# GRU, routed low-rank layer and top-2 mixture-of-experts feed-forward network

A Trainium2 kernel in raw Bass, and a series of changes to it. Each change is traced through the code, then its result is given.

The kernel first runs 64 GRU steps in laps while it prepares split fp16 weights, then loops over blocks in which the next 64 GRU steps run beside the feed-forward work of the block before. Each block has 12 head steps (routing, base and low-rank layer, grid sampling, gating) and four trips of 13 steps that stream two experts each through `up` and `down` tiles; the last block has no GRU left and runs as `last_blk` on the tensor engine. Most matmul operands are kept as a high and a low fp16 part, and most of their products are the sum of the three matmuls in `PARTS`. The tensor engine fills PSUM banks such as `pg`, `bank_up` and `bank_acc`, the scalar engine does the functions and most high parts, the vector engine most low parts and elementwise work, and the pool engine copies and the `y` tiles. Hand-written counting semaphores order the work, also between operations of one engine.

## The inputs

The reference program's inputs, by name, type and shape:

~~~text
x: float32 [4, 512, 512]
cond_2048: float32 [4, 512]
L0_cond_W_ih: float32 [512, 1536]
L0_cond_W_hh: float32 [512, 1536]
L0_cond_b_ih: float32 [1536]
L0_cond_b_hh: float32 [1536]
L0_ffn_weight: float32 [512, 512]
L0_ffn_lora_A: float32 [8, 16, 512]
L0_ffn_lora_B: float32 [8, 512, 16]
L0_ffn_router_w: float32 [8, 512]
L1_ffn_gate_w: float32 [8, 512]
L1_ffn_gate_b: float32 [8]
L1_ffn_w1: float32 [8, 1024, 512]
L1_ffn_b1: float32 [8, 1024]
L1_ffn_w2: float32 [8, 512, 512]
L1_ffn_b2: float32 [8, 512]
~~~

## The kernel

This version passes the check below. Parts that the changes do not touch are left out, as marked.

~~~python
import numpy as np
import concourse.bass as bass
from concourse import mybir
from contextlib import ExitStack
F32 = mybir.dt.float32
F16 = mybir.dt.float16
I32 = mybir.dt.int32
U32 = mybir.dt.uint32
ACT = mybir.ActivationFunctionType
ALU = mybir.AluOpType
B, T, D = 4, 512, 512
P = 128
K = D // P
TB = 64
NB = T // TB
N = B * TB
G3 = 3 * K
E = 8
RANK = 16
HALF = (K * 2 * D + K * D) // 2
HEAD = 12
ITERS = 4
STEPS = (TB - HEAD) // ITERS
CHUNK = 768
CONV = 2 * 2 * HALF // CHUNK
GIB = G3 * N
SPAN = 8
LAP = 2 * SPAN
LAPS = TB // LAP
assert LAPS * 4 == 2 * E and LAPS == B and 2 * LAPS == NB
TT = N // P
LORA_SCALE = 32.0 / RANK
AS, WS = 16.0, 64.0
PS = AS * WS
YS = AS / (PS * PS)
LEAD = 8
FREE = LEAD - 1
ORDER = [("up", 0), ("up", 1), ("down", 0), ("up", 2), ("down", 1), ("up", 3), ("down", 2),
         ("up", 4), ("down", 3), ("up", 5), ("down", 4), ("up", 6), ("down", 5), ("up", 7),
         ("down", 6), ("down", 7)]
EARLY = 3
BASE_CUT = (0, 0, 20, 36, 48)
PARTS = ((0, 0), (1, 0), (0, 1))
UP = [(half, k, w, a) for half in range(2) for k in range(K) for w, a in PARTS]
DOWN = [(h, w, a) for h in range(K) for w, a in PARTS]
LOW = [(t, k, w, a) for t in range(TT) for k in range(K) for w, a in PARTS]
GI = [(k, w, a) for k in range(K) for w, a in PARTS]
BASE = [(o, k, w, a) for o in range(K) for k in range(K) for w, a in PARTS]
SIZE = {"up": len(UP), "down": len(DOWN), "gi": len(GI)}
def pieces(order, slots):
    flat = [(kind, i, j) for kind, i in order for j in range(SIZE[kind])]
    return [flat[s * len(flat) // slots:(s + 1) * len(flat) // slots] for s in range(slots)]
def ended(slots, kind):
    return [[i for k, i, j in slot if k == kind and j == SIZE[kind] - 1] for slot in slots]
def adaln_ffn_kernel(nc, x, h0, grid, w_ih, w_hh, b_ih, b_hh, w_base, lora_a, lora_b, w_router,
                     w_gate, b_gate, w_moe, b1, b2, ident, sel_all, iota_e, iota_f, out):
    scratch = nc.dram_tensor("moe_split", (2 * E, P, 2, HALF), F16).ap()
    gates_in = nc.dram_tensor("gates_in", (NB, P, GIB), F32).ap()
    ctx = ExitStack()
    with ctx:
        def sb(name, shape, dt):
            return ctx.enter_context(nc.sbuf_tensor(name, shape, dt))
        def pb(name):
            return ctx.enter_context(nc.psum_tensor(name, [P, 512], F32))
        def sem(name):
            return ctx.enter_context(nc.semaphore(name))
# ... lines 67 to 156 left out
        S = {n: sem(n) for n in names}
# ... lines 158 to 165 left out
        TOP_CHAIN = 2 + 4 * TT
        GRU_CHAIN = 9
        GRID_CHAIN = 11 + 7 * K
        PAIR = pieces(ORDER, STEPS)
        UPS = ended(PAIR, "up")
        GIS = pieces([("gi", m) for m in range(G3)], SPAN)
        GI_ENDS = ended(GIS, "gi")
        def part_of(w, q):
            return w.rearrange("p (k n) -> p k n", k=K)[:, :, q * D:(q + 1) * D]
        def apart(engine):
            engine.sem_inc(passed[engine.engine], 1)
        @block.sync
        def _(sp):
            for q in range(3):
                sp.dma_start(part_of(wm32[0], q), part_of(w_ih, q)).then_inc(wih_in[q], 16)
                if q == 0:
                    sp.dma_start(xr[:, :, :], x[0]).then_inc(S["x_in"], 16)
                    for dst, src in ((bi[:, :], b_ih), (bh[:, :], b_hh), (h[:, :, :], h0),
                                     (b1s[:, :, :, :], b1), (b2f, b2),
                                     (bg16[:, :], b_gate.to_broadcast([P, E]))):
                        sp.dma_start(dst, src).then_inc(S["bias_in"], 16)
            for q in range(3):
                sp.dma_start(part_of(wm32[1], q), part_of(w_hh, q)).then_inc(whh_in[q], 16)
            for dst, src in ((idt[:, :], ident), (sela32[:, :, :], sel_all),
                             (iote[:, :], iota_e), (iotf[:, :], iota_f), (wr[:, :, :], w_router),
                             (wg[:, :, :], w_gate)):
                sp.dma_start(dst, src).then_inc(S["const_in"], 16)
            def at(i):
                return bass.ds(i, 1) if not isinstance(i, int) else slice(i, i + 1)
            def load_x(v):
                sp.wait_ge(S["x_split"], v)
                sp.dma_start(xr[:, :, :], x[at(v * (NB - 1) % NB)]).then_inc(S["x_in"], 16)
            def load_half(n, par):
                sp.dma_start(wm32[0][:, par * HALF:(par + 1) * HALF], w_moe[at(n)]).then_inc(stage_in[par], 16)
            load_x(1)
            sp.wait_ge(S["wih_split"], 3)
            load_half(0, 0)
            sp.wait_ge(S["whh_split"], 3)
            load_half(1, 1)
            load_x(2)
            sp.dma_start(g_in, grid[0:1].to_broadcast([P, D])).then_inc(S["grid_in"], 16)
            for dst, src in ((stage_l0[:, :], w_base), (st_la, lora_a), (st_lb, lora_b)):
                sp.dma_start(dst, src).then_inc(S["l0_in"], 16)
            def lap(it, more):
                for q in range(4):
                    v = it * 2 + (1 + q // 2)
                    if more and q % 2 == 0:
                        load_x(v + 2)
                    if more and q == 1:
                        sp.wait_ge(S["grid_chain"], it * GRID_CHAIN + 2)
                        sp.dma_start(g_in, grid[at(it + 1)].to_broadcast([P, D])).then_inc(S["grid_in"], 16)
                    n = it * 4 + q
                    sp.wait_ge(S["moe_lo"], (it * 4 + (q + 1)) * (HALF // CHUNK))
                    sp.dma_start(scratch[at(n)], wm[:, 1, q % 2]).then_inc(stored[q % 2], 16)
                    if more or q < 2:
                        load_half(it * 4 + (q + 2), q % 2)
                    if more:
                        sp.wait_ge(S["gi_done"], v * G3 + (q % 2 + 1) * (G3 // 2))
                        sl = slice((q % 2) * GIB // 2, (q % 2 + 1) * GIB // 2)
                        sp.dma_start(gates_in[at(v * (NB - 1) % NB), :, sl],
                                     gi[:, GIB + sl.start:GIB + sl.stop]).then_inc(gi_stored[q % 2], 16)
# ... lines 227 to 229 left out
            for par in range(2):
                sp.wait_ge(stored[par], 16 * E + 16)
                sp.wait_ge(gi_stored[par], 16 * (NB - 2) + 16)
            experts = scratch.rearrange("(e h) p l n -> e p h (l n)", h=2)
            def ffn_block(f, gi_next, x_next):
                if gi_next:
                    sp.wait_ge(S["h_ready"], f * TB + (TB + 1))
                    sp.dma_start(gi[:, bass.ds(f % 2 * GIB, GIB)],
                                 gates_in[at(f + 2)]).then_inc(S["gi_in"], 16)
                with sp.Fori(0, ITERS) as it:
                    for e in range(2):
                        sp.wait_ge(S["down_mm"], f * 32 + it * 8 + K * (e + 1))
                        sp.dma_start(wm[:, e].rearrange("p h l n -> p h (l n)"),
                                     experts[bass.ds(it * 2 + e, 1)]).then_inc(w_in[e], 16)
                if x_next:
                    sp.wait_ge(S["x1_done"], f * 2 + 2)
# ... lines 246 to 251 left out
            ffn_block(NB - 1, False, False)
            sp.wait_ge(S["out_stored"], 16 * NB + 16)
        @block.tensor
        def _(pe):
            mm = nc.tensor.matmul
            def gru(t, early=None):
                pe.wait_ge(S["h_ready"], t + 1)
                for g in (0, 2, 1):
                    if g == 1 and early:
                        early()
                    for j in range(K):
                        col = (g * K + j) * P
                        for k in range(K):
                            for w in range(2):
                                last = mm(pg[g][:, j], whh[:, w, k, col:col + P], hs[:, k],
                                          start=(k == 0 and w == 0), stop=(k == K - 1 and w == 1))
                    last.then_inc(S["gates_mm"], 1)
            def gi_piece(v, par, m, j):
                k, w, a = GI[j]
                if j == 0 and not (isinstance(v, int) and v * G3 + m < len(gi_bank)):
                    pe.wait_ge(S["gi_done"], v * G3 + (m + 1 - len(gi_bank)))
                i = mm(gi_bank[m % len(gi_bank)][:, 0:N], wih[:, w, k, m * P:(m + 1) * P],
                       xs[par][:, a, k],
                       start=(j == 0), stop=(j == len(GI) - 1))
                if j == len(GI) - 1:
                    i.then_inc(S["gi_mm"], 1)
            def up_piece(f, it, i, j):
                half, k, w, a = UP[j]
                e, tile = i // K, i % K
                if j == 0:
                    if tile == 0:
                        pe.wait_ge(w_in[e], (f * ITERS + it + 1) * 16)
                    if i == 0:
                        pe.wait_ge(S["sample_lo"], f + 2)
                    pe.wait_ge(S["act_done"], f * 32 + it * 8 + (i + FREE))
                at = k * 2 * D + half * D + tile * P
                r = mm(bank_up[i % 2][:, half * N:(half + 1) * N],
                       wm[:, e, at // HALF, w, at % HALF:at % HALF + P], hxs[:, a, k],
                       start=(k == 0 and w == 0 and a == 0), stop=(k == K - 1 and a == 1))
                if j == len(UP) - 1:
                    r.then_inc(S["up_mm"], 1)
            def down_piece(f, it, i, j):
                hh, w, a = DOWN[j]
                e, tile = i // K, i % K
                if j == 0:
                    pe.wait_ge(S["y_lo"], f * 32 + it * 8 + (i + 1 + LEAD))
                at = K * 2 * D + tile * D + hh * P
                r = mm(bank_acc[hh // 2][:, (hh % 2) * N:(hh % 2 + 1) * N],
                       wm[:, e, at // HALF, w, at % HALF:at % HALF + P], ys[:, i % 2, a],
                       start=False, stop=False, skip_group_check=True)
                if j == len(DOWN) - 1:
                    r.then_inc(S["down_mm"], 1)
            def base(f, first, last_):
                for o, k, w, a in BASE[first:last_]:
                    mm(bank_up[o // 2][:, (o % 2) * N:(o % 2 + 1) * N], wbase[:, w, k, o * P:(o + 1) * P], hxs[:, a, k],
                       start=(o % 2 == 0 and k == 0 and w == 0 and a == 0), stop=False, skip_group_check=True)
            def sample(first, last_):
                for l in range(first, last_):
                    for b in range(B):
                        dst = bank_acc[l // 2][:, (l % 2) * N + b * TB:(l % 2) * N + (b + 1) * TB]
                        for k in range(K):
                            for w, a in PARTS:
                                i = mm(dst, gm[:, w, b, k, l * P:(l + 1) * P], x1s[:, a, k, b * TB:(b + 1) * TB],
                                       start=(k == 0 and w == 0 and a == 0), stop=(k == K - 1 and a == 1))
                i.then_inc(S["sample_mm"], 1)
            def logits(w):
                for tt in range(TT):
                    for k in range(K):
                        i = mm(p_log[:, tt], hx[:, k, tt * P:(tt + 1) * P], w[:, k], start=(k == 0), stop=(k == K - 1))
                i.then_inc(S["router_mm"], 1)
            def head(s, f):
                if s == 0:
                    pe.wait_ge(S["h_hi"], f + 1)
                    pe.wait_ge(S["hx_copied"], f + 1)
                    logits(wr)
                if s == 1:
                    pe.wait_ge(S["h_lo"], f + 1)
                    for tt, k, w, a in LOW:
                        i = mm(bank_acc[0][:, tt * P:(tt + 1) * P], hxs[:, a, k, tt * P:(tt + 1) * P], wla[:, w, k],
                               start=(k == 0 and w == 0 and a == 0), stop=(k == K - 1 and a == 1))
                    i.then_inc(S["ax_mm"], 1)
                if s in (1, 2, 3, 4):
                    base(f, BASE_CUT[s - 1], BASE_CUT[s])
                if s == 3:
                    pe.wait_ge(S["axw_done"], f + 1)
                    for tt in range(TT):
                        i = mm(bank_acc[1][:, tt * P:(tt + 1) * P], axw[:, tt].rearrange("p e r -> p (e r)"), idt[:, :],
                               start=True, stop=True)
                    i.then_inc(S["axt_mm"], 1)
                if s == 4:
                    pe.wait_ge(S["ax_lo"], f + 1)
                    for o in range(K):
                        for w, a in PARTS:
                            i = mm(bank_up[o // 2][:, (o % 2) * N:(o % 2 + 1) * N], wlb[:, w, o * P:(o + 1) * P], axs[:, a],
                                   start=False, stop=(a == 1), skip_group_check=True)
                    i.then_inc(S["l0_mm"], 1)
                if s == 6:
                    pe.wait_ge(S["x1_lo"], f + 1)
                    sample(0, 2)
                if s == 7:
                    sample(2, 4)
                if s == 8:
                    pe.wait_ge(S["sample_done"], f * 2 + 2)
                    logits(wg)
                if s == 10:
                    pe.wait_ge(S["dense_w"], f * 2 + 2)
                    for tt in range(TT):
                        i = mm(p_wt[:, tt * P:(tt + 1) * P], tw[:, 2, tt], idt[:, :], start=True, stop=True)
                    i.then_inc(S["wt_mm"], 1)
                if s == 11:
                    pe.wait_ge(S["wt_lo"], f + 1)
                    for hh in range(K):
                        for w, a in PARTS:
                            mm(bank_acc[hh // 2][:, (hh % 2) * N:(hh % 2 + 1) * N], b2s[:, w, hh * P:(hh + 1) * P], wt[:, a],
                               start=(hh % 2 == 0 and w == 0 and a == 0), stop=False, skip_group_check=True)
            def weights_over_partitions(f, it):
                pe.wait_ge(S["wb_done"], f * ITERS + it + 1)
                for e in range(2):
                    for a in range(2):
                        i = mm(p_wb[:, e], sela[:, bass.ds(it * 2 + e, 1)] if not isinstance(it, int) else sela[:, it * 2 + e], wt[:, a], start=(a == 0), stop=(a == 1))
                i.then_inc(S["wb_mm"], 1)
            def lap(it, visits):
                for s in range(LAP):
                    c = s // SPAN
                    gru(it * LAP + s)
                    if c < visits:
                        if s % SPAN == 0:
                            pe.wait_ge(S["x_split"], it * 2 + (2 + c))
                        for _, m, j in GIS[s % SPAN]:
                            gi_piece(it * 2 + (1 + c), (1 + c) % 2, m, j)
            def blk(g):
                f = g - 1
                for s in range(HEAD):
                    gru(g * TB + s)
                    head(s, f)
                with pe.Fori(0, ITERS) as it:
                    def pieces_of(some):
                        for kind, i, j in some:
                            (up_piece if kind == "up" else down_piece)(f, it, i, j)
                    for s in range(STEPS):
                        gru(g * TB + it * STEPS + (HEAD + s), lambda: pieces_of(PAIR[s][:EARLY]))
                        if s == 0:
                            weights_over_partitions(f, it)
                        pieces_of(PAIR[s][EARLY:])
            def last_blk(f):
                def up(it, i):
                    for j in range(SIZE["up"]):
                        up_piece(f, it, i, j)
                def down(it, i):
                    for j in range(SIZE["down"]):
                        down_piece(f, it, i, j)
                def pair(it, more):
                    for i in range(2, 2 * K):
                        down(it, i - 2)
                        up(it, i)
                    down(it, 2 * K - 2)
                    if more:
                        weights_over_partitions(f, it + 1)
                        up(it + 1, 0)
                    down(it, 2 * K - 1)
                    if more:
                        up(it + 1, 1)
                for s in range(HEAD):
                    head(s, f)
                    if s >= HEAD - 2:
                        up(0, s - (HEAD - 2))
                weights_over_partitions(f, 0)
                with pe.Fori(0, ITERS - 1) as it:
                    pair(it, True)
                pair(ITERS - 1, False)
            pe.wait_ge(S["x_split"], 1)
            for m in range(G3):
                if m % K == 0:
                    pe.wait_ge(S["wih_split"], m // K + 1)
                for j in range(len(GI)):
                    gi_piece(0, 0, m, j)
            pe.wait_ge(S["whh_split"], 3)
            with pe.Fori(0, LAPS - 1) as it:
                lap(it, 2)
            lap(LAPS - 1, 1)
            pe.wait_ge(S["const_in"], 16 * 6)
            pe.wait_ge(S["l0_split"], 3)
            pe.wait_ge(S["grid_chain"], LAPS * GRID_CHAIN + 1)
            with pe.Fori(1, NB) as g:
                blk(g)
            last_blk(NB - 1)
        @block.scalar
        def _(act):
            def run(dst, src, func, **kw):
                return nc.scalar.activation(dst, src, func, **kw)
            def gru_r(t):
                act.wait_ge(S["r_pre"], t + 1)
                run(rg[:, :, :], pre[:, 0], ACT.Sigmoid, scale=1 / PS).then_inc(S["r_done"], 1)
            def gru_nz(t):
                act.wait_ge(S["n_pre"], t + 1)
                run(ng[:, :, :], na[:, :, :], ACT.Tanh, scale=1 / PS).then_inc(S["n_done"], 1)
                act.wait_ge(S["z_pre"], t + 1)
                run(zg[:, :, :], pre[:, 1], ACT.Sigmoid, scale=1 / PS).then_inc(S["z_done"], 1)
            def gi_out(v, m, half):
                act.wait_ge(S["gi_mm"], v * G3 + (m + 1))
                if half and m % (G3 // 2) == 0:
                    act.wait_ge(gi_stored[m // (G3 // 2)], v * 16)
                run(gi[:, half * GIB + m * N:half * GIB + (m + 1) * N], gi_bank[m % len(gi_bank)][:, 0:N],
                    ACT.Identity, bias=bi[:, m:m + 1]).then_inc(S["gi_done"], 1)
            def x_hi(v, par):
                act.wait_ge(S["x_in"], v * 16 + 16)
                if not (isinstance(v, int) and v < 2):
                    act.wait_ge(S["gi_mm"], v * G3 - G3)
                run(xs[par][:, 0], xr[:, :, :], ACT.Copy, scale=AS).then_inc(S["x_hi"], 1)
            def head_start(f):
                act.wait_ge(S["h_kept"], f * TB + (TB + 1))
                act.wait_ge(S["sample_lo"], f + 1)
                run(hx[:, 0:K // 2, :], hf_cols[:, 0:K // 2], ACT.Copy)
                act.wait_ge(S["down_mm"], f * 32 + LEAD)
                run(hxs[:, 0], hf_cols, ACT.Copy).then_inc(S["h_hi"], 1)
            def head_mid(s, f):
                if s == 5:
                    act.wait_ge(S["x1_done"], f * 2 + 2)
                    run(x1s[:, 0], x1[:, :, :], ACT.Copy, scale=AS).then_inc(S["x1_hi"], 1)
                if s == 9:
                    run(hxs[:, 0], hx[:, :, :], ACT.Copy).then_inc(S["sample_hi"], 1)
            def head_end(s, f):
                if s in (1, 8):
                    which = int(s == 8)
                    act.wait_ge(S["top_diff"], f * 2 + which + 1)
                    run(tpr[:, :, :], tdf[:, :, :], ACT.Sigmoid, scale=1 / AS).then_inc(S["top_prob"], 1)
                if s == 3:
                    act.wait_ge(S["axt_mm"], f + 1)
                    run(axs[:, 0], bank_acc[1][:, 0:N], ACT.Copy, scale=LORA_SCALE / WS).then_inc(S["ax_hi"], 1)
                if s in (6, 7):
                    q = s - 6
                    act.wait_ge(S["sample_mm"], f * 2 + (q + 1))
                    run(hx[:, 2 * q:2 * q + 2, :].rearrange("p k n -> p (k n)"), bank_acc[q][:, :], ACT.Copy,
                        scale=1 / WS).then_inc(S["sample_done"], 1)
                if s == 10:
                    act.wait_ge(S["wt_mm"], f + 1)
                    run(wt[:, 0], p_wt, ACT.Copy, scale=AS).then_inc(S["wt_hi"], 1)
            def tile_mid(f, it, i):
                act.wait_ge(S["y_done"], f * 32 + it * 8 + (i + 1 + LEAD))
                act.wait_ge(S["down_mm"], f * 32 + it * 8 + (i + FREE))
                run(ys[:, i % 2, 0], lin[:, i % 2], ACT.Copy).then_inc(S["y_hi"], 1)
            def tile_end(f, it, i):
                act.wait_ge(S["up_mm"], f * 32 + it * 8 + (i + 1))
                act.wait_ge(S["y_done"], f * 32 + it * 8 + (i + FREE))
                run(glu[:, i % 2], bank_up[i % 2][:, 0:N], ACT.Sigmoid, scale=1.702 / PS,
                    bias=b1sig[:, bass.ds(it * 2 + i // K, 1), i % K]).then_inc(S["sig_done"], 1)
            def l0_hi(q):
                act.wait_ge(S["l0_in"], 48)
                dst, src = ((wbase[:, 0].rearrange("p k n -> p (k n)"), stage_l0[:, :]),
                            (wla[:, 0].rearrange("p k n -> p (k n)"), st_la), (wlb[:, 0], st_lb))[q]
                run(dst, src, ACT.Copy, scale=WS).then_inc(S["l0_hi"], 1)
            def lap(it, visits):
                for s in range(LAP):
                    gru_r(it * LAP + s)
                    gru_nz(it * LAP + s)
                    for c in range(CONV):
                        if c * LAP // CONV == s:
                            moe_hi(it, c)
                    c, at = s // SPAN, s % SPAN
                    if c < visits:
                        for m in (GI_ENDS[at - 1] if at else []) + (GI_ENDS[at] if at == SPAN - 1 else []):
                            gi_out(it * 2 + (1 + c), m, 1)
                    if visits == 2 and at == 1:
                        x_hi(it * 2 + (2 + c), c % 2)
                    if visits == 1 and s in (9, 10, 11):
                        l0_hi(s - 9)
            def blk(g, gru_on):
                f = g - 1
                head_start(f)
                for s in range(HEAD):
                    if gru_on:
                        gru_r(g * TB + s)
                    head_mid(s, f)
                    if gru_on:
                        gru_nz(g * TB + s)
                    head_end(s, f)
                with act.Fori(0, ITERS) as it:
                    for s in range(STEPS):
                        t = g * TB + it * STEPS + (HEAD + s)
                        if gru_on:
                            gru_r(t)
                        if s:
                            for i in UPS[s - 1]:
                                tile_mid(f, it, i)
                        if gru_on:
                            gru_nz(t)
                        for i in UPS[s]:
                            tile_end(f, it, i)
                    assert not UPS[STEPS - 1]
            def moe_hi(it, c):
                per = HALF // CHUNK
                q = c // per
                if c % per == 0:
                    act.wait_ge(stage_in[q % 2], (it * 2 + (q // 2 + 1)) * 16)
                    act.wait_ge(stored[q % 2], (it * 2 + (q // 2 + 1)) * 16)
                at = (c % per) * CHUNK
                run(wm[:, 1, q % 2, 0, at:at + CHUNK], wm32[0][:, (q % 2) * HALF + at:(q % 2) * HALF + at + CHUNK],
                    ACT.Copy, scale=WS).then_inc(S["moe_hi"], 1)
            for q in range(3):
                act.wait_ge(wih_in[q], 16)
                run(part_of(wih[:, 0].rearrange("p k n -> p (k n)"), q), part_of(wm32[0], q), ACT.Copy,
                    scale=WS).then_inc(S["wih_hi"], 1)
                if q == 0:
                    x_hi(0, 0)
            act.wait_ge(S["setup_dve"], 2)
            for q in range(3):
                act.wait_ge(whh_in[q], 16)
                run(part_of(whh[:, 0].rearrange("p k n -> p (k n)"), q), part_of(wm32[1], q), ACT.Copy,
                    scale=WS).then_inc(S["whh_hi"], 1)
                for m in range(q * K, (q + 1) * K):
                    gi_out(0, m, 0)
                if q == 0:
                    act.wait_ge(S["bias_in"], 16 * 6)
                    run(b2s[:, 0], b2f, ACT.Copy, scale=WS).then_inc(S["b2_hi"], 1)
            x_hi(1, 1)
            act.wait_ge(S["const_in"], 16 * 6)
            run(sela[:, :, :], sela32[:, :, :], ACT.Copy).then_inc(S["sel_ready"], 1)
            with act.Fori(0, LAPS - 1) as it:
                lap(it, 2)
# ... lines 571 to 576 left out
        def _(dve):
            V = nc.vector
            tt_, ts_, stt_ = V.tensor_tensor, V.tensor_scalar, V.scalar_tensor_tensor
            def gru(t, base):
                n = [0]
                def link(i, *also):
                    n[0] += 1
                    i.then_inc(S["gru_chain"], 1)
                    for name in also:
                        dve.wait_ge(S[name], t + 1)
                    dve.wait_ge(S["gru_chain"], t * GRU_CHAIN + n[0])
                window = gi[:, bass.ds(base, GIB)].rearrange("p (m b t) -> p m b t", b=B, t=TB)
                def gates(g):
                    return now[:, g * K:(g + 1) * K]
                link(V.tensor_copy(now[:, :, :], window[:, :, :, 0:1]))
                dve.wait_ge(S["gates_mm"], t * 3 + 1)
                link(tt_(part[:, 0], pg[0][:, :, 0], gates(0), ALU.add))
                tt_(pre[:, 0], pg[0][:, :, 1], part[:, 0], ALU.add).then_inc(S["r_pre"], 1)
                dve.wait_ge(S["h_kept"], t + 1)
                dve.wait_ge(S["gates_mm"], t * 3 + 2)
                link(tt_(part[:, 2], pg[2][:, :, 0], bn[:, :, :], ALU.add))
                link(tt_(pre[:, 2], pg[2][:, :, 1], part[:, 2], ALU.add), "r_done")
                link(tt_(rn[:, :, :], pre[:, 2], rg[:, :, :], ALU.mult))
                tt_(na[:, :, :], rn[:, :, :], gates(2), ALU.add).then_inc(S["n_pre"], 1)
                dve.wait_ge(S["gates_mm"], t * 3 + 3)
                link(tt_(part[:, 1], pg[1][:, :, 0], gates(1), ALU.add))
                tt_(pre[:, 1], pg[1][:, :, 1], part[:, 1], ALU.add).then_inc(S["z_pre"], 1)
                dve.wait_ge(S["n_done"], t + 1)
                link(stt_(dh[:, :, :], ng[:, :, :], -AS, h[:, :, :], ALU.mult, ALU.add), "z_done")
                link(tt_(zd[:, :, :], dh[:, :, :], zg[:, :, :], ALU.mult))
                stt_(hs[:, :, 0], ng[:, :, :], AS, zd[:, :, :], ALU.mult, ALU.add)
                link(stt_(h[:, :, :], ng[:, :, :], AS, zd[:, :, :], ALU.mult, ALU.add))
                tt_(hs[:, :, 1], h[:, :, :], hs[:, :, 0], ALU.subtract).then_inc(S["h_ready"], 1)
                assert n[0] == GRU_CHAIN, n
            def x_lo(v, par):
                dve.wait_ge(S["x_hi"], v + 1)
                stt_(xs[par][:, 1], xr[:, :, :], AS, xs[par][:, 0], ALU.mult, ALU.subtract).then_inc(S["x_split"], 1)
            def top_a(which, f):
                base = (f * 2 + which) * TOP_CHAIN
# ... lines 616 to 629 left out
                tt_(tdf[:, :, 0:1], top[:, :, 0:1], top[:, :, 1:2], ALU.subtract)
                tt_(tdf[:, :, 1:2], top[:, :, 1:2], top[:, :, 0:1], ALU.subtract).then_inc(S["top_diff"], 1)
                dve.wait_ge(S["top_chain"], base + (1 + 2 * TT))
                V.tensor_copy(tif[:, :, :], tix[:, :, 0:2]).then_inc(S["top_chain"], 1)
            def top_b(which, f):
                base = (f * 2 + which) * TOP_CHAIN
                dve.wait_ge(S["top_chain"], base + (2 + 2 * TT))
                dve.wait_ge(S["top_prob"], f * 2 + which + 1)
                for tt in range(TT):
                    for c in range(2):
                        ts_(tw[:, c, tt], iote[:, :], tif[:, tt, c:c + 1], tpr[:, tt, c:c + 1], ALU.is_equal, ALU.mult
                            ).then_inc(S["top_chain"], 1)
                dve.wait_ge(S["top_chain"], base + TOP_CHAIN)
                tt_(tw[:, 2], tw[:, 0], tw[:, 1], ALU.add).then_inc(S["dense_w"], 1)
                if not which:
                    dve.wait_ge(S["dense_w"], f * 2 + 1)
                    dve.wait_ge(S["ax_mm"], f + 1)
                    tt_(axw[:, :, :, :], p_ax, tw[:, 2].unsqueeze(3).to_broadcast([P, TT, E, RANK]),
                        ALU.mult).then_inc(S["axw_done"], 1)
            def head(s, f):
                if s == 0:
                    dve.wait_ge(S["h_hi"], f + 1)
                    tt_(hxs[:, 1], hf_cols, hxs[:, 0], ALU.subtract).then_inc(S["h_lo"], 1)
                if s in (1, 8):
                    top_a(int(s == 8), f)
                if s in (2, 9):
                    top_b(int(s == 9), f)
                if s == 3:
                    dve.wait_ge(S["ax_hi"], f + 1)
                    stt_(axs[:, 1], bank_acc[1][:, 0:N], LORA_SCALE / WS, axs[:, 0], ALU.mult, ALU.subtract).then_inc(S["ax_lo"], 1)
                if s == 4:
                    dve.wait_ge(S["l0_mm"], f + 1)
                    dve.wait_ge(S["x_in"], f * 16 + (NB + 1) * 16)
                    dve.wait_ge(S["out_stored"], f * 16 + 16)
                    for q in range(2):
                        sl = slice(2 * q, 2 * q + 2)
                        stt_(x1[:, sl, :].rearrange("p k n -> p (k n)"), bank_up[q][:, :], 1 / PS,
                             xr[:, sl, :].rearrange("p k n -> p (k n)"), ALU.mult, ALU.add).then_inc(S["x1_done"], 1)
                if s == 5:
                    dve.wait_ge(S["x1_hi"], f + 1)
                    stt_(x1s[:, 1], x1[:, :, :], AS, x1s[:, 0], ALU.mult, ALU.subtract).then_inc(S["x1_lo"], 1)
                if s == 10:
                    dve.wait_ge(S["sample_hi"], f + 1)
                    tt_(hxs[:, 1], hx[:, :, :], hxs[:, 0], ALU.subtract).then_inc(S["sample_lo"], 1)
                    dve.wait_ge(S["wt_hi"], f + 1)
                    stt_(wt[:, 1], p_wt, AS, wt[:, 0], ALU.mult, ALU.subtract).then_inc(S["wt_lo"], 1)
            def tile(f, it, i):
                e = it * 2 + i // K
                if i == 0:
                    dve.wait_ge(S["wb_done"], f * ITERS + it + 2)
                dve.wait_ge(S["up_mm"], f * 32 + it * 8 + (i + 1))
                dve.wait_ge(S["y_lo"], f * 32 + it * 8 + (i + FREE))
                dve.wait_ge(S["sig_done"], f * 32 + it * 8 + (i + 1))
                stt_(lin[:, i % 2], bank_up[i % 2][:, N:2 * N], b1s[:, bass.ds(e, 1), 1, i % K],
                     wb[:, i // K], ALU.add, ALU.mult)
                stt_(glu[:, i % 2], bank_up[i % 2][:, 0:N], b1s[:, bass.ds(e, 1), 0, i % K],
                     glu[:, i % 2], ALU.add, ALU.mult).then_inc(S["act_done"], 1)
            def moe_lo(it, c):
                per = HALF // CHUNK
                q = c // per
                at = (c % per) * CHUNK
                dve.wait_ge(S["moe_hi"], it * CONV + (c + 1))
                stt_(wm[:, 1, q % 2, 1, at:at + CHUNK], wm32[0][:, (q % 2) * HALF + at:(q % 2) * HALF + at + CHUNK],
                     WS, wm[:, 1, q % 2, 0, at:at + CHUNK], ALU.mult, ALU.subtract).then_inc(S["moe_lo"], 1)
            def l0_lo(q):
                dve.wait_ge(S["l0_hi"], q + 1)
                dst, src, hi = ((wbase[:, 1].rearrange("p k n -> p (k n)"), stage_l0[:, :],
                                 wbase[:, 0].rearrange("p k n -> p (k n)")),
                                (wla[:, 1].rearrange("p k n -> p (k n)"), st_la, wla[:, 0].rearrange("p k n -> p (k n)")),
                                (wlb[:, 1], st_lb, wlb[:, 0]))[q]
                stt_(dst, src, WS, hi, ALU.mult, ALU.subtract).then_inc(S["l0_split"], 1)
            def lap(it, visits):
                for s in range(LAP):
                    gru(it * LAP + s, it * LAP + s)
                    if visits == 2 and s % SPAN == 2:
                        x_lo(it * 2 + (2 + s // SPAN), s // SPAN % 2)
                    if visits == 1 and s in (10, 11, 12):
                        l0_lo(s - 10)
                    for c in range(CONV):
                        if c * LAP // CONV == s:
                            moe_lo(it, c)
            def blk(g, gru_on):
                f = g - 1
                if gru_on:
                    dve.wait_ge(S["gi_in"], g * 16)
                for s in range(HEAD):
                    if gru_on:
                        gru(g * TB + s, g % 2 * GIB + s)
                    head(s, f)
                with dve.Fori(0, ITERS) as it:
                    for s in range(STEPS):
                        if gru_on:
                            gru(g * TB + it * STEPS + (HEAD + s), g % 2 * GIB + it * STEPS + (HEAD + s))
                        if s == 0:
                            dve.wait_ge(S["act_done"], f * 32 + it * 8 + LEAD)
                            dve.wait_ge(S["wb_mm"], f * ITERS + it + 1)
                            ts_(wb[:, :, :], p_wb, YS / AS, None, ALU.mult).then_inc(S["wb_done"], 1)
                        for i in UPS[s]:
                            tile(f, it, i)
                dve.wait_ge(S["down_mm"], f * 32 + (32 + LEAD))
                for q in range(2):
                    v = x1[:, 2 * q:2 * q + 2, :].rearrange("p k n -> p (k n)")
                    stt_(v, bank_acc[q][:, :], 1 / PS, v, ALU.mult, ALU.add).then_inc(S["final_done"], 1)
            n = [0]
            def step(i):
                n[0] += 1
                i.then_inc(S["setup_dve"], 1)
                dve.wait_ge(S["setup_dve"], n[0])
            dve.wait_ge(S["bias_in"], 16 * 6)
            step(tt_(bi[:, 0:2 * K], bi[:, 0:2 * K], bh[:, 0:2 * K], ALU.add))
# ... lines 740 to 753 left out
            step(V.tensor_copy(hs[:, :, 0], h[:, :, :]))
            tt_(hs[:, :, 1], h[:, :, :], hs[:, :, 0], ALU.subtract).then_inc(S["h_ready"], 1)
            for q in range(3):
                dve.wait_ge(S["whh_hi"], q + 1)
# ... lines 758 to 761 left out
            dve.wait_ge(S["b2_hi"], 1)
            stt_(b2s[:, 1], b2f, WS, b2s[:, 0], ALU.mult, ALU.subtract).then_inc(S["b2_split"], 1)
            dve.wait_ge(S["gi_done"], G3)
            with dve.Fori(0, LAPS - 1) as it:
                lap(it, 2)
            lap(LAPS - 1, 1)
            dve.wait_ge(S["gi_done"], NB * G3)
            dve.wait_ge(S["const_in"], 16 * 6)
            with dve.Fori(1, NB) as g:
# ... lines 771 to 773 left out
        def _(pool):
            Q = nc.gpsimd
            def keep(t, col):
                pool.wait_ge(S["h_ready"], t + 2)
                apart(pool)
                dst = hf[:, :, :, col:col + 1] if isinstance(col, int) else hf[:, :, :, bass.ds(col, 1)]
                Q.tensor_copy(dst, h[:, :, :]).then_inc(S["h_kept"], 1)
            def grid_op(j, it):
                b = it * GRID_CHAIN + 1
# ... lines 783 to 828 left out
            def tile_y(f, it, i):
                pool.wait_ge(S["act_done"], f * 32 + it * 8 + (i + 1 + LEAD))
                Q.tensor_tensor(lin[:, i % 2], glu[:, i % 2], lin[:, i % 2], ALU.mult).then_inc(S["y_done"], 1)
                pool.wait_ge(S["y_hi"], f * 32 + it * 8 + (i + 1))
                Q.tensor_tensor(ys[:, i % 2, 1], lin[:, i % 2], ys[:, i % 2, 0], ALU.subtract).then_inc(S["y_lo"], 1)
            def lap(it):
                for s in range(LAP):
                    keep(it * LAP + s, it * LAP + s)
                    for j in range(GRID_CHAIN):
                        if j * LAP // GRID_CHAIN == s:
                            grid_op(j, it)
            def blk(g, gru_on):
                f = g - 1
                pool.wait_ge(S["h_kept"], f * TB + (TB + 1))
                pool.wait_ge(S["sample_lo"], f + 1)
                apart(pool)
                Q.tensor_copy(hx[:, K // 2:, :], hf_cols[:, K // 2:]).then_inc(S["hx_copied"], 1)
                if gru_on:
                    pool.wait_ge(S["hx_copied"], f + 1)
                    pool.wait_ge(S["h_lo"], f + 1)
                    apart(pool)
                for s in range(HEAD):
                    if gru_on:
                        keep(g * TB + s, s)
                with pool.Fori(0, ITERS) as it:
                    for s in range(STEPS):
                        if gru_on:
                            keep(g * TB + it * STEPS + (HEAD + s), it * STEPS + (HEAD + s))
                        for i in UPS[s]:
                            tile_y(f, it, i)
# ... lines 859 to 874 left out
def kernel(**inputs):
# ... lines 876 to 881 left out
    def rows(w):
        return w.reshape(-1, P, w.shape[-1]).transpose(1, 0, 2)
# ... lines 884 to 912 left out
    args = [nc.dram_tensor(f"in_{k}", v.shape, _mybir.dt.from_np(v.dtype), kind="ExternalInput").ap()
            for k, v in arrays.items()]
    out = nc.dram_tensor("out", (NB, P, K, N), F32, kind="ExternalOutput").ap()
# ... lines 916 to 920 left out
~~~

## The check

Each version is built for the chip and then run in the instruction-level simulator with its race detector on. The run must end, and the outputs must be finite and agree with the reference within bounds. A version can fail by a data race (a PSUM bank conflict among them), a semaphore race, a deadlock, NaN or inf, wrong values, a read of memory that it has not written, or a refusal by the build. The simulator fills memory that was never written with NaN and refuses most reads of bytes that still belong to an earlier tile.

## Change 1, to the kernel above

~~~diff
--- before.py
+++ after.py
@@ -39,7 +39,7 @@
          ("up", 4), ("down", 3), ("up", 5), ("down", 4), ("up", 6), ("down", 5), ("up", 7),
          ("down", 6), ("down", 7)]
 EARLY = 3
-BASE_CUT = (0, 0, 20, 36, 48)
+BASE_CUT = (0, 0, 24, 40, 48)
 PARTS = ((0, 0), (1, 0), (0, 1))
 UP = [(half, k, w, a) for half in range(2) for k in range(K) for w, a in PARTS]
 DOWN = [(h, w, a) for h in range(K) for w, a in PARTS]
@@ -367,8 +367,10 @@
             def weights_over_partitions(f, it):
                 pe.wait_ge(S["wb_done"], f * ITERS + it + 1)
                 for e in range(2):
+                    n = it * 2 + e
+                    pick = sela[:, n] if isinstance(n, int) else sela[:, bass.ds(n, 1)]
                     for a in range(2):
-                        i = mm(p_wb[:, e], sela[:, bass.ds(it * 2 + e, 1)] if not isinstance(it, int) else sela[:, it * 2 + e], wt[:, a], start=(a == 0), stop=(a == 1))
+                        i = mm(p_wb[:, e], pick, wt[:, a], start=(a == 0), stop=(a == 1))
                 i.then_inc(S["wb_mm"], 1)
             def lap(it, visits):
                 for s in range(LAP):
@@ -656,7 +658,8 @@
                     top_b(int(s == 9), f)
                 if s == 3:
                     dve.wait_ge(S["ax_hi"], f + 1)
-                    stt_(axs[:, 1], bank_acc[1][:, 0:N], LORA_SCALE / WS, axs[:, 0], ALU.mult, ALU.subtract).then_inc(S["ax_lo"], 1)
+                    stt_(axs[:, 1], bank_acc[1][:, 0:N], LORA_SCALE / WS, axs[:, 0], ALU.mult,
+                         ALU.subtract).then_inc(S["ax_lo"], 1)
                 if s == 4:
                     dve.wait_ge(S["l0_mm"], f + 1)
                     dve.wait_ge(S["x_in"], f * 16 + (NB + 1) * 16)
~~~

The change moves the cut points in `BASE_CUT` so that `head` issues the `base` matmuls in different shares over its steps, computes the `sela` operand once per expert in `weights_over_partitions`, and rewraps one line. Two things are to be checked: whether `pick` addresses the same `sela` entry for both matmuls of an expert, and whether each `bank_up` range is free and its `hxs` operand complete when `base` reaches it.

`weights_over_partitions` receives a loop register in `blk`, `it + 1` inside `pair`'s loop, and the integer 0 once in `last_blk`. `n` is an integer only in that last call, giving entries 0 and 1; elsewhere `bass.ds(n, 1)` takes the single entry `it * 2 + e`. The `a` loop varies only `wt[:, a]` and the flags, so both matmuls of an expert use one entry.

`BASE` holds 12 matmuls per `o`. The new cuts issue 0 to 23 (`bank_up[0]`) in step 2, 24 to 39 (`bank_up[1]`) in step 3 and 40 to 47 in step 4, in unchanged order, with the `start` matmuls 0 and 24 first and still in steps 2 and 3, so neither bank is entered in an earlier step than before. An earlier block's tile reads end with `act_done`, which follows `sig_done`; `y_lo` follows `act_done`, and down tile 7 awaited all eight tiles ahead on this queue.

Step 1 has no `base` share and awaits `h_lo`, so `hxs` is complete. Its next writer, in scalar step 9, comes after `x1_done`, hence after `l0_mm`; the Trainium skill's PSUM page has matmuls complete in program order, so all 48 have read it.

Verdict: it passes the check.

Result: the version passed the check.

## Change 2, to the kernel above

~~~diff
--- before.py
+++ after.py
@@ -413,8 +413,8 @@
                         up(it + 1, 1)
                 for s in range(HEAD):
                     head(s, f)
-                    if s >= HEAD - 2:
-                        up(0, s - (HEAD - 2))
+                    if s >= HEAD - 3 and s < HEAD - 1:
+                        up(0, s - (HEAD - 3))
                 weights_over_partitions(f, 0)
                 with pe.Fori(0, ITERS - 1) as it:
                     pair(it, True)
@@ -721,7 +721,6 @@
                         if gru_on:
                             gru(g * TB + it * STEPS + (HEAD + s), g % 2 * GIB + it * STEPS + (HEAD + s))
                         if s == 0:
-                            dve.wait_ge(S["act_done"], f * 32 + it * 8 + LEAD)
                             dve.wait_ge(S["wb_mm"], f * ITERS + it + 1)
                             ts_(wb[:, :, :], p_wb, YS / AS, None, ALU.mult).then_inc(S["wb_done"], 1)
                         for i in UPS[s]:
~~~

The change issues the first two `up` tiles of `last_blk` one head step earlier and drops the vector engine's `act_done` wait before it rewrites `wb`. Two things are to be checked: whether every `tile` read of `wb` is ordered before the next `ts_` into it in all blocks, and whether `up(0, 0)` and `up(0, 1)` find `sample_lo` reachable and their `bank_up` ranges free.

`wb` is rewritten once per trip by `ts_(wb[:, :, :], p_wb, YS / AS, None, ALU.mult)` and read by the `lin` operation of eight tiles. With the wait gone, in the last block, which has no `gru`, only the `wb_mm` wait stands between one trip's tiles and the next rewrite. In `blk`, each trip's `weights_over_partitions` is issued behind the earlier trip's down tile 7. In `last_blk`, `pair` issues `down(it, 2 * K - 2)`, then `weights_over_partitions(f, it + 1)`, then `down(it, 2 * K - 1)`. Down tile 6 awaits `y_lo` at offset 6 + 1 + 8 = 15; tile 7 is 16. So `wb_mm` covers tiles 0 to 6, and tile 7's read of `wb[:, 1]` has no semaphore before the next trip's write.

`sample_lo` needs `sample_hi` from scalar step 9, ahead of `wt_hi`, so it is reachable; `x1`'s reads of `bank_up` precede the `x1_lo` awaited in step 6.

Whether a chip would be harmed is not settled: tile 7's `glu` operation lies between, and the Trainium skill's VectorE page says one intervening operation removes the same-engine read-after-write hazard it measured, but it reports no measurement of a write after a read. The race detector still demands a semaphore, and `wb` is a race.

Verdict: it fails with a data race.

Result: the version failed with a data race.

~~~text
RaceCondition: Single-core race (core 0)
WRITE(wb) without proper synchronization with prior op READ(wb) which is DVE instruction #8038, but this WRITE is only synchronized with DVE instructions through #8037.
Prior Instruction I-13296 : DVE TensorScalarPtr out=[dt.float32@lin_set+256:[[512, 128], [1, 256]]] in=[dt.float32@bank_up1_set+256:[[512, 128], [1, 256]], dt.float32@b1s_set:R[DVE_tmp_13301][[64, 128], [8, 1]], dt.float32@wb_set+256:[[512, 128], [1, 256]]] op0=AluOpType.add reverse0=False op1=AluOpType.mult reverse1=False apply_transpose=False is_tensor_scalar_addr=False is_scalar_tensor_tensor=True is_tensor_tensor_scan=False negate_second_output=False 
[cut]
~~~

## Change 3, on top of change 1

~~~diff
--- before.py
+++ after.py
@@ -645,7 +645,6 @@
                 tt_(tw[:, 2], tw[:, 0], tw[:, 1], ALU.add).then_inc(S["dense_w"], 1)
                 if not which:
                     dve.wait_ge(S["dense_w"], f * 2 + 1)
-                    dve.wait_ge(S["ax_mm"], f + 1)
                     tt_(axw[:, :, :, :], p_ax, tw[:, 2].unsqueeze(3).to_broadcast([P, TT, E, RANK]),
                         ALU.mult).then_inc(S["axw_done"], 1)
             def head(s, f):
@@ -658,8 +657,7 @@
                     top_b(int(s == 9), f)
                 if s == 3:
                     dve.wait_ge(S["ax_hi"], f + 1)
-                    stt_(axs[:, 1], bank_acc[1][:, 0:N], LORA_SCALE / WS, axs[:, 0], ALU.mult,
-                         ALU.subtract).then_inc(S["ax_lo"], 1)
+                    stt_(axs[:, 1], bank_acc[1][:, 0:N], LORA_SCALE / WS, axs[:, 0], ALU.mult, ALU.subtract).then_inc(S["ax_lo"], 1)
                 if s == 4:
                     dve.wait_ge(S["l0_mm"], f + 1)
                     dve.wait_ge(S["x_in"], f * 16 + (NB + 1) * 16)
@@ -672,10 +670,10 @@
                     dve.wait_ge(S["x1_hi"], f + 1)
                     stt_(x1s[:, 1], x1[:, :, :], AS, x1s[:, 0], ALU.mult, ALU.subtract).then_inc(S["x1_lo"], 1)
                 if s == 10:
+                    dve.wait_ge(S["wt_hi"], f + 1)
+                    stt_(wt[:, 1], p_wt, AS, wt[:, 0], ALU.mult, ALU.subtract).then_inc(S["wt_lo"], 1)
                     dve.wait_ge(S["sample_hi"], f + 1)
                     tt_(hxs[:, 1], hx[:, :, :], hxs[:, 0], ALU.subtract).then_inc(S["sample_lo"], 1)
-                    dve.wait_ge(S["wt_hi"], f + 1)
-                    stt_(wt[:, 1], p_wt, AS, wt[:, 0], ALU.mult, ALU.subtract).then_inc(S["wt_lo"], 1)
             def tile(f, it, i):
                 e = it * 2 + i // K
                 if i == 0:
~~~

The change drops the `ax_mm` wait before `axw` is computed in `top_b`, computes `wt_lo` before `sample_lo` in step 10 of the vector engine's `head`, and rejoins one line. Two things are to be checked: whether `wt_hi` can arrive with `sample_lo` not yet raised, and whether the read of `p_ax` stays ordered after the matmuls that write it in every block.

In step 10 the tensor engine awaits `dense_w` at `f * 2 + 2`, raised by `top_b` in step 9, issues the `p_wt` matmuls and raises `wt_mm`; the scalar engine then raises `wt_hi`. The tensor engine's wait on `sample_lo` at `f + 2` is in `up(0, 0)`, called after `head(10, f)`, or after all 12 head steps in `blk`. So `wt_hi` arrives with `sample_lo` unraised, and the swap closes no circle.

`p_ax` is the 2 x 8 x 16 = 256 columns of `bank_acc[0]` that the 24 `LOW` matmuls fill in step 1. While the GRU runs, the vector engine's `gru` in step 2 awaits `gates_mm` of matmuls queued behind `LOW`, which orders the read. `last_blk` calls no `gru`, so for `f` = 7 that order is absent.

There the waits of `top_b` are `top_chain`, `top_prob` and `dense_w`. The vector engine raises the first and last, and the scalar engine raises `top_prob` after the vector engine's `top_diff`; none reports `LOW`. The vector engine can read `bank_acc[0]` while the tensor engine writes it. By the Trainium skill's PSUM page that is a real bank collision.

Verdict: it fails with a data race.

Result: the version failed with a data race.

~~~text
PsumBankConflict: PSUM bank conflict (core 0): DVE READ(bank_acc0) and the earlier PE WRITE(bank_acc0) both use PSUM bank 4, partitions 0-31, and nothing orders them: the earlier instruction is PE instruction #60668 and engine DVE is only synchronized with PE instructions through #60644. Two engines may not access one 2048-byte PSUM bank within the same 32-partition quadrant at the same time, reads included and whether or not their bytes overlap (here partitions 0-127 on PE and 0-127 on DVE): the bank is one single-ported RAM per partition and the hardware does not arbitrate. On trn2 the NEFF runs to completion and NRT reports TRAINIUM_NC_ERROR_TYPE_PSUM_COLLISION (NRT_EXEC_COMPLETED_WITH_ERR, code 1004), a colliding read can return corrupted data and a colliding Activation or DVE write is mostly dropped; measured for every pairing of a PE write, an Activation read or write and a DVE read or write in one block, clean across quadrants and across banks. Order the two with a semaphore wait, or put them on different banks. (neuron-cc's scheduler fences such pairs, in a pass concourse does not run; Tile serializes the accesses to each PSUM bank.)
[cut]
~~~
